# A change to a kernel

A Trainium2 kernel in raw Bass. Each change is traced through the code before it is run; then its result is given, and at the end why.

## The inputs

From the reference program:

~~~python
kernel_name = 'mk_early_fusion_embed_d1_tok_img768_r4_0c78fc'
~~~

The reference program's inputs, by name, type and shape:

~~~text
x: float32 [32, 64, 64, 3]
x_txt: int32 [32, 77]
itok_BS_0_99: int32 [32, 77]
itok_BS_1_36498: int32 [32, 77]
itok_BS_0_2047: int32 [32, 77]
fside_BS_concept_values: float32 [32, 77]
mask_BS_f1_0: float32 [32, 77]
mask_BS_i2_0: int32 [32, 77]
L0_tok_W: float32 [768, 192]
L0_tok_b: float32 [192]
L0_tok_pos_emb: float32 [16, 192]
L0_txt_concept_emb: float32 [12500, 192]
L0_txt_segment_emb: float32 [3, 192]
L0_txt_w_age: float32 [1, 16]
L0_txt_phi_age: float32 [1, 16]
L0_txt_merge_w: float32 [193, 192]
L0_txt_merge_b: float32 [192]
L0_txt_proj_w: float32 [240, 192]
L0_txt_proj_b: float32 [192]
L0_attn_W_Q: float32 [12, 192, 64]
L0_attn_b_Q: float32 [12, 64]
L0_attn_W_K: float32 [12, 192, 64]
L0_attn_b_K: float32 [12, 64]
L0_attn_W_V: float32 [12, 192, 64]
L0_attn_b_V: float32 [12, 64]
L0_attn_W_O: float32 [12, 64, 192]
L0_attn_b_O: float32 [192]
L0_ffn_ln1_g: float32 [192]
L0_ffn_ln1_b: float32 [192]
L0_ffn_qkv_w: float32 [192, 576]
L0_ffn_proj_w: float32 [192, 192]
L0_ffn_proj_b: float32 [192]
L0_ffn_ln2_g: float32 [192]
L0_ffn_ln2_b: float32 [192]
L0_ffn_gate_w: float32 [192, 8]
L0_ffn_gate_b: float32 [8]
L0_ffn_w1: float32 [8, 192, 768]
L0_ffn_b1: float32 [8, 768]
L0_ffn_w2: float32 [8, 768, 192]
L0_ffn_b2: float32 [8, 192]
~~~

## The kernel

This version passes the check below. Parts that the changes do not touch are left out, as marked.

~~~python
import math
from contextlib import ExitStack
import numpy as np
import concourse.bass as bass
from concourse import mybir
ALU = mybir.AluOpType
ACT = mybir.ActivationFunctionType
AX = mybir.AxisListType
F32 = mybir.dt.float32
I32 = mybir.dt.int32
F32R = mybir.dt.float32r
B, S_TXT, N_PATCH = 32, 77, 16
S = S_TXT + N_PATCH
D = 192
HALF = D // 2
VOCAB, N_SEG, T_EMB, MAX_POS = 12500, 3, 16, 512
HEADS, DH1, DH2 = 12, 64, 16
E, FF = 8, 768
EPS = 1e-5
NEG = -1e30
TT = 112
NT = B * S_TXT // TT
assert NT * TT == B * S_TXT
PEEL = 8
PATCH, IMG = 16, 64
KP = PATCH * PATCH * 3
# ... lines 27 to 29 left out
G = 4
NG = B // G
SL = 96
GT = G * SL
UH = 4
UN = HEADS // UH
PAIRS = HEADS * DH1 // 128
SIXES = 2
TOPK = 2
ROW = D + 2
REGION = -(-(B * S + 128) // 128) * 128
SLOTS = TOPK * B * S
NTILE = -(-SLOTS // 128) + E - 1 + (-(-SLOTS // 128) + E - 1) % 2
W_COLS = 2 * FF + FF // 128 * D + D
SPARE = NTILE - SLOTS // 128 + 1
XS_ROWS = E * REGION + SPARE * 128
Y_ROWS = SLOTS + (E + SPARE) * 128
LP, CJ = 124, 6
NP_ = B * S // (LP * CJ)
ROUTE = 28
ROUTE_SEL = 17
MAGIC = 1.5 * 2.0 ** 23
# ... lines 52 to 54 left out
def at_least(eng, sem, value):
    if not isinstance(value, int) or value > 0:
        eng.wait_ge(sem, value)
class Body:
    def __init__(self, n, i):
        self.n, self.i = n, i
        self.has_a, self.has_b, self.has_c, self.has_n = parts_of(n)
        self.fills, self.units = fills_of(n), units_of(n)
        self.steps = len(self.units) + LAG_PROJ + 2
        self.units_before = count_before(n, i, units_of, 1)
        self.fills_before = count_before(n, i, fills_of, 1) + 2
        self.bank_fills_before = count_before(n, i, fills_of, 2) + 1
    def fill(self, *label):
        k = self.fills.index(label)
        return k % 2, self.fills_before + k, self.bank_fills_before + k // 2
FIRST_FULL, LAST_FULL = 2, NG - 2
NORM_STEP = 4
LAG_T, LAG_PV, LAG_PROJ = 3, 4, 6
def parts_of(n):
    return n < NG, 1 <= n <= NG, n >= 2, n < NG - 1
def count_before(n, i, of, per):
    first = sum(len(of(m)) for m in range(n)) // per
    if isinstance(i, int):
        return first
    each = len(of(n)) // per
    return i * each + (first - n * each)
def units_of(n):
    a, b, _, _ = parts_of(n)
    return [(kind, g, u) for g in range(G) for u in range(UN) for kind, on in (("a", a), ("b", b)) if on]
def posts_of(n, step):
    units, found = units_of(n), []
    for lag in (LAG_PROJ + 1, LAG_PROJ):
        k = step - lag
        if 0 <= k < len(units) and units[k][2] == UN - 1:
            kind, g, _ = units[k]
            if lag == LAG_PROJ:
                found += [("zT", g, 0), ("zT", g, 1)] if kind == "a" else [("z2T", g)]
            else:
                found += [("wo", g)] if kind == "a" else [("pj", g)]
    if parts_of(n)[3] and step == len(units) + 1:
        found += [("nT", 0), ("nT", 1)]
    return found
def front_of(n):
    a, b, c, _ = parts_of(n)
    part = {"q": a, "k": a, "v": a, "yT": b, "q2": b, "k2": b, "v2": b, "h2T": c, "gate": c, "rank": c}
    f = [(w, k) for k in range(PAIRS) for w in ("q", "k")]
    f += [("v", 0, 0), ("v", 0, 1), ("h2T", 0), ("v", 1, 0), ("h2T", 1), ("v", 1, 1), ("yT", 0), ("v", 2, 0), ("yT", 1), ("v", 2, 1),
          ("gate",), ("v", 3, 0), ("q2", 0), ("k2", 0), ("v", 3, 1), ("q2", 1), ("k2", 1), ("v2", 0), ("v2", 1), ("rank",)]
    return [label for label in f if part[label[0]]]
def fills_of(n):
    return front_of(n) + [label for step in range(len(units_of(n)) + LAG_PROJ + 2) for label in posts_of(n, step)]
def program(nc, t, out):
    def dram(name, shape):
        return nc.dram_tensor(name, shape, F32, kind="Internal").ap()
    txt_d = dram("txt_d", [B * S_TXT, D])
    img_d = dram("img_d", [B * N_PATCH, D])
    ord_d = dram("ord_d", [B, S_TXT])
# ... lines 112 to 115 left out
    with ctx:
        scope = [ctx]
        def sb(name, shape, dt=F32):
            return scope[0].enter_context(nc.sbuf_tensor(name, shape, dt))
        def sem(name):
            return ctx.enter_context(nc.semaphore(name))
        banks = [ctx.enter_context(nc.psum_tensor(f"bank{k}", [128, 512], F32)) for k in range(8)]
# ... lines 123 to 147 left out
        earlier = sb("earlier", [SL, SL])
        head_rows = sb("head_rows", [HALF, HEADS // SIXES])
# ... lines 150 to 152 left out
        h_in = sb("h_in", [SL, G, D])
        nT = sb("nT", [HALF + 1, 2, GT])
        v1 = sb("v1", [SL, G, HEADS, DH1 + 1])
        k2bd = sb("k2bd", [HALF, HEADS, G, SL])
        v2 = sb("v2", [SL, G, HEADS, DH2 + 1])
# ... lines 158 to 176 left out
        n0 = sb("n0", [SL, G, D])
# ... lines 178 to 223 left out
        eT = sb("eT", [SL, 2, UH * SL])
# ... lines 225 to 230 left out
        rc = {n: sb(f"rc_{n}", [SL, G]) for n in ("m1", "i1", "m2", "i2", "gap", "ex", "den", "w1", "w2")}
# ... lines 232 to 247 left out
        moe_scope.close()
        s = {n: sem(n) for n in """vco_loaded tokens_loaded sine_rows_loaded text_w_loaded img_loaded
            order_chain order_stored order_loaded img_w_loaded img_sel_ready tok_staged tokT_done tok_ready ids_ready masks_ready arg_chain arg_ready sines_ready
            f1_cols_ready gathered_first gathered_rest ident_ready pool_chain pool_consts attn_pool_consts
            patchT_done patchT_out img_done img_ready img_stored
            f1_ready f1T_done f1T_ready merge_done blend_half merged sines_copied f2T_done f2T_ready feat_done gelu_done seg_chain text_ready
            text_stored0 text_stored1 attn_w_loaded attn_vec_ready qkv_w_loaded weights_split nT_hi
            h_loaded res_ready keep_ready n1pb_ready
            fill_done fill_free0 fill_free1 score_done score_out smax_done shifted exp_done et_done et_out pv_done zinv_done z_out
            r_ready r_stored route gap_ready ex_ready pos_ready rows_copied scattered runsum_ready counts_done tables
            tables_ready tails_stored0 tails_stored1 spare_stored zero_rows_ready attn_end moe_ones
            xt_loaded0 xt_loaded1 xt_loaded2 xt_loaded3 xT_done xT_ready up_done0 up_done1 w1_copied0 w1_copied1 hid_ready0 hid_ready1
            down_done y_biased y_ready y_stored0 y_stored1
            r_loaded0 r_loaded1 r_loaded2 r_loaded3 ya_loaded0 ya_loaded1 ya_loaded2 ya_loaded3 yb_loaded0 yb_loaded1
            last_chain last_out out_stored apart""".split()}
        for e in range(E):
            s[f"expert_loaded{e}"] = sem(f"expert_loaded{e}")
        for k in range(4):
            for n in ("stats", "mv", "var", "rstd", "norm"):
                s[f"ln{k}_{n}"] = sem(f"ln{k}_{n}")
        g_bank, s_bank, t_bank, z_bank = banks[0:2], banks[2:4], banks[4:6], banks[6:8]
        def patch_source(k):
            return t["x"][8 * k:8 * k + 8].rearrange("b (ph i) (pw j) c -> (b ph) pw i (j c)", i=PATCH, j=PATCH)
        def img_loads():
            return [(w_img[:], t["L0_tok_W"].rearrange("(c p) d -> p c d", p=128)),
                    (img_add[0:N_PATCH, :], t["L0_tok_pos_emb"]),
                    (img_add[N_PATCH:N_PATCH + 1, :], t["L0_tok_b"].unsqueeze(0))]
        def text_loads():
            pairs = [(w_merge[:, 0, :], t["L0_txt_merge_w"][0:C1, :]),
                     (w_merge[0:C1 - 1, 1, :], t["L0_txt_merge_w"][C1:D + 1, :]),
                     (w_merge[C1 - 1:C1, 1, :], t["L0_txt_merge_b"].unsqueeze(0)),
                     (w_feat[:, 0, :], t["L0_txt_proj_w"][0:C2, :]),
                     (w_feat[0:C2 - 2, 1, :], t["L0_txt_proj_w"][C2:, :]),
                     (w_feat[C2 - 2:C2 - 1, 1, :], t["L0_txt_proj_b"].unsqueeze(0)),
                     (w_feat[C2 - 1:C2, 1, :], t["L0_txt_proj_b"].unsqueeze(0))]
            pairs += [(seg_rows[:, k, :], t["L0_txt_segment_emb"][k:k + 1, :].broadcast_to([TT, D])) for k in range(N_SEG)]
            return pairs
# ... lines 285 to 301 left out
        def qkv_loads():
            pairs = [(wv[HALF:HALF + 1, 1, :], t["L0_attn_b_V"].rearrange("h e -> (h e)").unsqueeze(0))]
            for c in range(2):
                for to, name in ((wq, "L0_attn_W_Q"), (wk_, "L0_attn_W_K"), (wv, "L0_attn_W_V")):
                    pairs.append((to[0:HALF, c, :].rearrange("p (h e) -> p h e", h=HEADS), t[name][:, c * HALF:(c + 1) * HALF, :].rearrange("h d e -> d h e")))
            return pairs
        def expert_loads(e):
            cols = experts_w[:, e]
            return [(cols[0:HALF, 0:2 * FF].rearrange("p (c f) -> p c f", c=2), t["L0_ffn_w1"][e].rearrange("(c p) f -> p c f", p=HALF)),
                    (cols[HALF:HALF + 1, 0:2 * FF].rearrange("p (c f) -> p c f", c=2), t["L0_ffn_b1"][e:e + 1, :].unsqueeze(1).broadcast_to([1, 2, FF])),
                    (cols[:, 2 * FF:2 * FF + FF // 128 * D].rearrange("p (c d) -> p c d", d=D), t["L0_ffn_w2"][e].rearrange("(c p) d -> p c d", p=128)),
                    (cols[:, W_COLS - D:], t["L0_ffn_b2"][e:e + 1, :].broadcast_to([128, D]))]
        def expert_cols(e, first, count):
            return experts_w[:, bass.ds(e, 1), first:first + count].rearrange("p a b -> p (a b)")
        def text_steps(eng, step, before_drain=None):
            for k in range(PEEL):
                step(k // 2, k % 2)
            with eng.Fori(PEEL // 2, NT // 2) as i:
                for p in range(2):
                    step(i, p)
            for k in range(NT, NT + 6):
                if k == NT + 1 and before_drain:
                    before_drain()
                step(k // 2, k % 2)
        def tile_at(i, p, lag):
            if isinstance(i, int) and not 0 <= 2 * i + p - lag < NT:
                return None
            return i * 2 + (p - lag), (p - lag) % 2
        def attn_bodies(eng, body):
            for n in range(FIRST_FULL + 1):
                body(Body(n, n))
            with eng.Fori(FIRST_FULL + 1, LAST_FULL + 1) as i:
                body(Body(FIRST_FULL, i))
            for n in range(LAST_FULL + 1, NG + 2):
                body(Body(n, n))
        def expert_steps(eng, step):
            for k in range(E):
                step(k // 4, k % 4)
            with eng.Fori(E // 4, NTILE // 4) as i:
                for p in range(4):
                    step(i, p)
            for k in range(NTILE // 4 * 4, NTILE + 2):
                step(k // 4, k % 4)
        def xtile_at(i, p, lag):
            if isinstance(i, int) and not 0 <= 4 * i + p - lag < NTILE:
                return None
            return i * 4 + (p - lag), (p - lag) % 4
        def store_tails(eng, k):
            eng.wait_ge(s["tables_ready"], 1)
            eng.wait_ge(s["zero_rows_ready"], 1)
            for e in range(k, E, 2):
                row = eng.value_load(tail_row[0:1, e:e + 1], min_val=0, max_val=E * REGION - 128)
                eng.dma_start(xs_d[bass.ds(row, 128), :], zero_rows[:, e, :]).then_inc(s[f"tails_stored{k}"], 16)
        def copy_w1(eng, copy, h, i, p):
            if (at := xtile_at(i, p, -1)) is None:
                return
            tile, place = at
            if isinstance(tile, int) and tile < E:
                eng.wait_ge(s[f"expert_loaded{tile}"], 16 * len(expert_loads(tile)))
            now = eng.value_load(tile_expert[0:1, bass.ds(tile, 1)], min_val=0, max_val=E - 1)
            at_least(eng, s[f"up_done{h}"], tile - 1)
            half = slice(h * (FF // 2), (h + 1) * (FF // 2))
            copy(w1_now[:, place % 2, :, half], expert_cols(now, 0, 2 * FF)[0:HALF + 1].rearrange("p (c f) -> p c f", c=2)[:, :, half]).then_inc(s[f"w1_copied{h}"], 1)
        def half_count(i, p, lag):
            return i * 2 + (p - lag) // 2
        def evacuated(eng, b, *label):
            bank, _, before = b.fill(*label)
            eng.wait_ge(s[f"fill_free{bank}"], before + 1)
        def filled(eng, b, *label):
            bank, before, _ = b.fill(*label)
            eng.wait_ge(s["fill_done"], before + 1)
            return g_bank[bank], s[f"fill_free{bank}"]
        def wait_apart(eng, sem, value):
            at_least(eng, sem, value)
            if not isinstance(value, int):
                eng.sem_inc(s["apart"], 1)
# ... lines 378 to 380 left out
            def flat_tokens(a):
                return a.rearrange("b s -> (b s)").rearrange("(n k) -> n k", k=TT)
# ... lines 383 to 404 left out
            def load_h(g):
                at_least(sp, s["ln0_norm"], g * G)
                at_least(sp, s["res_ready"], g)
                sp.dma_start(h_in[0:N_PATCH, :, :], img_d.rearrange("(b s) d -> s b d", s=N_PATCH)[:, bass.ds(g * G, G), :]).then_inc(s["h_loaded"], 16)
                sp.dma_start(h_in[N_PATCH:S, :, :], txt_d.rearrange("(b s) d -> s b d", s=S_TXT)[:, bass.ds(g * G, G), :]).then_inc(s["h_loaded"], 16)
            def store_text(i, p):
                if (at := tile_at(i, p, 5)) is not None:
                    tile, par = at
                    sp.wait_ge(s["text_ready"], tile + 1)
                    sp.dma_start(txt_d[bass.ds(tile * TT, TT), :], txt_h[:, par, :]).then_inc(s[f"text_stored{par}"], 16)
            def load_first_group():
                sp.wait_ge(s["img_stored"], 64)
                for par in range(2):
                    sp.wait_ge(s[f"text_stored{par}"], 16 * (NT // 2 - 3))
                sp.wait_ge(s["attn_pool_consts"], 1)
                load_h(0)
# ... lines 421 to 423 left out
            def body(b):
                if b.has_n:
                    load_h(b.i + 1)
                if b.has_b:
                    g = b.i - 1
                    sp.wait_ge(s["r_ready"], (g + 1) * G)
                    sp.dma_start(r_d.rearrange("(b s) d -> s b d", s=S)[:, bass.ds(g * G, G), :], h_keep[0:S, :, :]).then_inc(s["r_stored"], 16)
# ... lines 431 to 434 left out
            def load_expert(e):
                for to, of in expert_loads(e):
                    sp.dma_start(to, of).then_inc(s[f"expert_loaded{e}"], 16)
            load_expert(0)
            load_expert(1)
            def pieces(a, k):
                return a.rearrange("(p j) d -> p j d", p=LP)[:, k * CJ:(k + 1) * CJ, :]
# ... lines 442 to 445 left out
            def load_tile(tile, place):
                row = sp.value_load(tile_row[0:1, bass.ds(tile, 1)], min_val=0, max_val=XS_ROWS - 128)
                sp.dma_start(xt[:, place, :], xs_d[bass.ds(row, 128), :]).then_inc(s[f"xt_loaded{place}"], 16)
            for k in range(2):
                load_tile(k, k)
            def load_ahead(i, p):
                if (at := xtile_at(i, p, -2)) is not None:
                    at_least(sp, s[f"y_stored{p % 2}"], half_count(i, p, 0) * 16)
                    load_tile(*at)
                if isinstance(i, int) and 4 * i + p + 2 < E:
                    load_expert(4 * i + p + 2)
# ... lines 457 to 470 left out
        def _(pool):
            links = [0]
            def link(ins):
                links[0] += 1
                ins.then_inc(s["pool_chain"], 1)
                pool.wait_ge(s["pool_chain"], links[0])
# ... lines 477 to 536 left out
            link(pool.memset(v1[:, :, :, DH1:DH1 + 1], 1.0))
            pool.memset(v2[:, :, :, DH2:DH2 + 1], 1.0).then_inc(s["attn_pool_consts"], 1)
            def power(k, g):
                pool.wait_ge(s[f"ln{k}_var"], g + 1)
                pool.tensor_tensor(lns[k]["rstd"][:], lns[k]["var"][:], neg_half[:], ALU.pow).then_inc(s[f"ln{k}_rstd"], 1)
            def next_residual(g):
                at_least(pool, s["ln1_norm"], g * G)
                at_least(pool, s["keep_ready"], g)
                pool.wait_ge(s["h_loaded"], (g + 1) * 32)
                pool.tensor_tensor(h_res[:], h_in[:], bo_row[:].unsqueeze(1).broadcast_to([SL, G, D]), ALU.add).then_inc(s["res_ready"], 1)
            power(0, 0)
            pool.wait_ge(s["attn_w_loaded"], 16 * len(attn_loads()))
# ... lines 549 to 552 left out
            def shift(b, k):
                if 0 <= k < len(b.units):
                    at = k % 4
                    pool.wait_ge(s["smax_done"], b.units_before + k + 1)
                    pool.tensor_tensor(score[:, at], score[:, at], smax[:, at].unsqueeze(2).broadcast_to([SL, UH, SL]),
                                       ALU.subtract).then_inc(s["shifted"], 1)
            def scatter(b, k):
                if b.has_c and k < TOPK * G:
                    g, choice = k // TOPK, k % TOPK
                    if k == 0:
                        pool.wait_ge(s["pos_ready"], b.i - 1)
                        wait_apart(pool, s["rows_copied"], b.i - 1)
                    pool.indirect_dma_start(out=xs_d, out_offset=bass.IndirectOffsetOnAxis(ap=posi[0:S, choice, g:g + 1], axis=0),
                                            in_=rows[0:S, choice, g, :], in_offset=None).then_inc(s["scattered"], 16)
            def residual_row(b, step):
                for label in posts_of(b.n, step):
                    if label[0] == "pj":
                        g = label[1]
                        evacuated(pool, b, "pj", g)
                        pool.tensor_tensor(h_keep[:, g], x2[:, g], h_keep[:, g], ALU.add).then_inc(s["r_ready"], 1)
            def body(b):
                for step in range(b.steps + 1):
                    if b.has_n and step == NORM_STEP + 1:
                        power(0, b.i + 1)
                    shift(b, step)
                    scatter(b, step)
                    residual_row(b, step - 1)
                if b.has_a:
                    power(1, b.i)
                if b.has_b:
                    power(3, b.i - 1)
                if b.has_a:
                    power(2, b.i)
                    evacuated(pool, b, "wo", G - 1)
                    if b.has_b:
                        wait_apart(pool, s["r_stored"], b.i * 16)
                    pool.tensor_copy(h_keep[:], h_res[:]).then_inc(s["keep_ready"], 1)
                    pool.tensor_tensor(n1_pb[:], n1[:], pb_row[:].unsqueeze(1).broadcast_to([SL, G, D]), ALU.add).then_inc(s["n1pb_ready"], 1)
                if b.has_b:
                    pool.wait_ge(s["ln3_norm"], b.i * G)
                    wait_apart(pool, s["scattered"], (b.i - 1) * (16 * TOPK * G))
                    pool.tensor_copy(rows[:, 1, :, 0:D], rows[:, 0, :, 0:D]).then_inc(s["rows_copied"], 1)
                if b.has_n:
                    next_residual(b.i + 1)
            attn_bodies(pool, body)
            def scatter_rows(i, p):
                if (at := xtile_at(i, p, 1)) is not None:
                    tile, place = at
                    wait_apart(pool, s["y_ready"], tile + 1)
                    pool.indirect_dma_start(out=y_d, out_offset=bass.IndirectOffsetOnAxis(ap=xt[:, place, D:D + 1].bitcast(I32), axis=0),
                                            in_=y_row[:, place % 2, :], in_offset=None).then_inc(s[f"y_stored{place % 2}"], 16)
            expert_steps(pool, scatter_rows)
        @block.scalar
        def _(act):
# ... lines 607 to 613 left out
            for k in range(4):
                for h in range(2):
                    act.wait_ge(s["patchT_done"], 2 * k + h + 1)
                    at_least(act, s["img_done"], k - 1)
                    act.copy(patchT[:, k % 2, 3 * h:3 * h + 3, :].rearrange("p a b -> p (a b)"), t_bank[h][:, 0:384]).then_inc(s["patchT_out"], 1)
                act.wait_ge(s["img_done"], k + 1)
                act.copy(img_h[:, k, :], banks[2 + k % 2][:, 0:D]).then_inc(s["img_ready"], 1)
            act.wait_ge(s["arg_ready"], 1)
            act.activation(turns[:], arg[:], ACT.Sin).then_inc(s["sines_ready"], 1)
            act.wait_ge(s["sines_ready"], 1)
            def text(i, p):
                if (at := tile_at(i, p, 0)) is not None:
# ... lines 626 to 633 left out
                    at_least(act, s["merged"], tile - 1)
                    act.copy(f1[:, par, :], f1all[:, bass.ds(tile, 1), :].rearrange("p a b -> p (a b)")).then_inc(s["f1_ready"], 1)
                    at_least(act, s["f2T_done"], tile - 1)
                    act.copy(f2[:, par, D:F2W - 2], turns[:, bass.ds(tile, 1), :].rearrange("p a b -> p (a b)")).then_inc(s["sines_copied"], 1)
                if (at := tile_at(i, p, 4)) is not None:
                    tile, par = at
# ... lines 640 to 642 left out
            def copy_nT(bank, pair):
                return act.copy(nT[0:HALF].bitcast(F32R)[:, :, pair * 2 * SL:(pair + 1) * 2 * SL].rearrange("p c (g t) -> p c g t", g=2),
                                bank[0:HALF, 0:4 * SL].rearrange("p (g c t) -> p c g t", g=2, c=2))
            def first_nT():
                act.wait_ge(s["attn_pool_consts"], 1)
                for pair in range(2):
                    act.wait_ge(s["fill_done"], pair + 1)
                    copy_nT(g_bank[pair], pair).then_inc(s["nT_hi"], 1)
            text_steps(act, text, first_nT)
            act.wait_ge(s["attn_vec_ready"], 1)
            for par in range(2):
                act.wait_ge(s[f"text_stored{par}"], 16 * (NT // 2))
            def body(b):
                for label in front_of(b.n):
                    what, k = label[0], label[-1]
                    if what == "q":
                        bank, free = filled(act, b, *label)
                        act.activation(qT[:, k, :], bank[:, 0:GT], ACT.Identity, bias=bq[:, k:k + 1], scale=DH1 ** -0.5).then_inc(free, 1)
                    elif what == "k":
                        bank, free = filled(act, b, *label)
                        for j in range(2):
                            ins = act.activation(kbd[64 * j:64 * j + 64, k, :, j, :], bank[64 * j:64 * j + 64, 0:GT].rearrange("p (g t) -> p g t", g=G),
                                                 ACT.Identity, bias=bk[64 * j:64 * j + 64, k:k + 1])
                        ins.then_inc(free, 1)
                    elif what == "v":
                        bank, free = filled(act, b, *label)
                        act.copy(v1[:, label[1], 6 * k:6 * k + 6, 0:DH1], bank[0:SL, 0:6 * DH1].rearrange("p (h e) -> p h e", h=6)).then_inc(free, 1)
                    elif what == "q2":
                        bank, free = filled(act, b, *label)
                        act.mul(q2T[:, k, :], bank[0:HALF, 0:GT], DH2 ** -0.5).then_inc(free, 1)
                    elif what == "k2":
                        bank, free = filled(act, b, *label)
                        for j in range(HEADS // SIXES):
                            ins = act.mul(k2bd[:, k * (HEADS // SIXES) + j].rearrange("p g t -> p (g t)"), bank[0:HALF, 0:GT], head_rows[:, j:j + 1])
                        ins.then_inc(free, 1)
                    elif what == "v2":
                        bank, free = filled(act, b, *label)
                        act.copy(v2[:, 2 * k:2 * k + 2, :, 0:DH2].rearrange("p g h e -> p (g h) e"),
                                 bank[0:SL, 0:2 * D].rearrange("p (h e) -> p h e", e=DH2)).then_inc(free, 1)
                if b.has_c:
                    act.wait_ge(s["gap_ready"], b.i - 1)
                    act.activation(rc["ex"][:], rc["gap"][:], ACT.Exp).then_inc(s["ex_ready"], 1)
                for step in range(b.steps):
                    k = step - LAG_T
                    if 0 <= k < len(b.units):
                        act.wait_ge(s["et_done"], b.units_before + k + 1)
                        at_least(act, s["pv_done"], b.units_before + k - 1)
                        act.copy(eT[:, k % 2, :], t_bank[k % 2][0:SL, 0:UH * SL]).then_inc(s["et_out"], 1)
                    k = step - LAG_T + 1
                    if 0 <= k < len(b.units):
                        act.wait_ge(s["shifted"], b.units_before + k + 1)
                        act.activation(score[:, k % 4], score[:, k % 4], ACT.Exp).then_inc(s["exp_done"], 1)
                    for label in posts_of(b.n, step):
                        if label[0] == "zT":
                            bank, free = filled(act, b, *label)
                            act.copy(z1T[:, 3 * label[2]:3 * label[2] + 3, :].rearrange("p a b -> p (a b)"), bank[:, 0:3 * SL]).then_inc(free, 1)
                        if label[0] == "z2T":
                            bank, free = filled(act, b, *label)
                            act.copy(z2T[:].rearrange("p a b -> p (a b)"), bank[0:HALF, 0:2 * SL]).then_inc(free, 1)
                        if label[0] == "nT":
                            bank, free = filled(act, b, *label)
                            copy_nT(bank, label[1]).then_inc(s["nT_hi"], 1)
            attn_bodies(act, body)
            store_tails(act, 1)
            act.wait_ge(s["attn_end"], 1)
            act.wait_ge(s["r_stored"], 16 * NG)
            def expert(i, p):
                tile = i * 4 + p
                copy_w1(act, act.copy, 1, i, p)
                if xtile_at(i, p, 0) is not None:
                    for h in range(2):
                        act.wait_ge(s[f"up_done{h}"], tile + 1)
                        at_least(act, s["down_done"], tile - 1)
                        act.activation(hidT[:, p % 2, h * (FF // 2):(h + 1) * (FF // 2)], banks[2 + h][:, 0:FF // 2], ACT.Gelu).then_inc(s[f"hid_ready{h}"], 1)
# ... lines 717 to 719 left out
        def _(dve):
# ... lines 721 to 742 left out
            def link(ins):
                chain[0] += 1
                ins.then_inc(s["arg_chain"], 1)
                dve.wait_ge(s["arg_chain"], chain[0])
# ... lines 747 to 764 left out
            def text(i, p):
                if (at := tile_at(i, p, 1)) is not None:
                    tile, par = at
                    dve.wait_ge(s["merge_done"], tile + 1)
                    if isinstance(i, int):
                        dve.wait_ge(s["masks_ready"], 2 + N_SEG)
                    dve.tensor_scalar(blend[:, par, :], banks[2 + par][0:TT, 0:D], keep[:, bass.ds(tile, 1), 0], None, ALU.mult).then_inc(s["blend_half"], 1)
                    dve.wait_ge(s["blend_half"], tile + 1)
                    at_least(dve, s["f2T_done"], tile - 1)
                    dve.scalar_tensor_tensor(f2[:, par, 0:D], f1[:, par, 0:D], keep[:, bass.ds(tile, 1), 1], blend[:, par, :], ALU.mult, ALU.add).then_inc(s["merged"], 1)
                if (at := tile_at(i, p, 0)) is not None:
                    tile, par = at
# ... lines 777 to 784 left out
                if (at := tile_at(i, p, 5)) is not None:
# ... lines 786 to 788 left out
                    for k in range(N_SEG):
# ... lines 790 to 793 left out
                        else:
                            ins.then_inc(s["text_ready"], 1)
            def stats_of(k, g, src):
                ln = lns[k]
                for j in range(G):
                    dve.bn_stats(ln["stats"][:, j], src[:, j]).then_inc(s[f"ln{k}_stats"], 1)
                wait_apart(dve, s[f"ln{k}_stats"], (g + 1) * G)
                for j in range(G):
                    dve.bn_aggr(ln["mv"][:, j], ln["stats"][:, j]).then_inc(s[f"ln{k}_mv"], 1)
                dve.wait_ge(s[f"ln{k}_mv"], (g + 1) * G)
                dve.tensor_scalar(ln["var"][:], ln["mv"][:, :, 1], EPS, None, ALU.add).then_inc(s[f"ln{k}_var"], 1)
            def normalise(k, g, dst, src):
                ln = lns[k]
                dve.wait_ge(s[f"ln{k}_rstd"], g + 1)
                for j in range(G):
                    dve.tensor_scalar(dst[:, j], src[:, j], ln["mv"][:, j, 0:1], ln["rstd"][:, j:j + 1], ALU.subtract, ALU.mult).then_inc(s[f"ln{k}_norm"], 1)
            def rest_nT(bank, pair, copies):
                dve.wait_ge(s["nT_hi"], copies)
                at = slice(pair * 2 * SL, (pair + 1) * 2 * SL)
                return dve.tensor_tensor(nT_lo[:].bitcast(F32R)[:, :, at].rearrange("p c (g t) -> p c g t", g=2),
                                         bank[0:HALF, 0:4 * SL].rearrange("p (g c t) -> p c g t", g=2, c=2),
                                         nT[0:HALF, :, at].rearrange("p c (g t) -> p c g t", g=2), ALU.subtract)
            def first_norm():
                dve.wait_ge(s["attn_w_loaded"], 16 * len(attn_loads()))
                dve.tensor_scalar(bq[:], bq[:], DH1 ** -0.5, None, ALU.mult).then_inc(s["attn_vec_ready"], 1)
                dve.wait_ge(s["attn_pool_consts"], 1)
                dve.wait_ge(s["h_loaded"], 32)
                stats_of(0, 0, h_in)
                normalise(0, 0, n0, h_in)
                for pair in range(2):
                    rest_nT(g_bank[pair], pair, pair + 1).then_inc(s[f"fill_free{pair}"], 1)
            text_steps(dve, text, first_norm)
            for par in range(2):
                dve.wait_ge(s[f"text_stored{par}"], 16 * (NT // 2))
            def affine_copy(bank, free, pair, dst, scale, shift):
                for c in range(2):
                    ins = dve.tensor_scalar(dst[:, c, pair * 2 * SL:(pair + 1) * 2 * SL].rearrange("p (g t) -> p g t", g=2),
                                            bank[0:HALF, 0:4 * SL].rearrange("p (g c t) -> p c g t", g=2, c=2)[:, c],
                                            scale[:, c:c + 1], shift[:, c:c + 1], ALU.mult, ALU.add)
                ins.then_inc(free, 1)
            wide3 = [SL, G, E]
            def bc(a):
                return a.unsqueeze(2).broadcast_to(wide3)
            def route(b):
                g, n = b.i - 2, [0]
                def link(ins):
                    n[0] += 1
                    ins.then_inc(s["route"], 1)
                    dve.wait_ge(s["route"], g * ROUTE + n[0])
                bank, free = filled(dve, b, "gate")
                ends = from_end[:].unsqueeze(1).broadcast_to(wide3)
                dve.tensor_tensor(rt["logit"][:], bank[0:SL, 0:G * E].rearrange("p (g e) -> p g e", g=G), gb_row[:].unsqueeze(1).broadcast_to(wide3), ALU.add).then_inc(free, 1)
                evacuated(dve, b, "gate")
                link(dve.tensor_reduce(rc["m1"][:], rt["logit"][:], AX.X, ALU.max))
                link(dve.tensor_tensor(rt["eq"][:], rt["logit"][:], bc(rc["m1"][:]), ALU.is_equal))
                link(dve.tensor_tensor(rt["mark"][:], rt["eq"][:], ends, ALU.mult))
                link(dve.tensor_reduce(rc["i1"][:], rt["mark"][:], AX.X, ALU.max))
                link(dve.tensor_tensor(rt["pick1"][:], bc(rc["i1"][:]), ends, ALU.is_equal))
                link(dve.scalar_tensor_tensor(rt["rest"][:], rt["pick1"][:], NEG, rt["logit"][:], ALU.mult, ALU.add))
                link(dve.tensor_reduce(rc["m2"][:], rt["rest"][:], AX.X, ALU.max))
                dve.tensor_tensor(rc["gap"][:], rc["m2"][:], rc["m1"][:], ALU.subtract).then_inc(s["gap_ready"], 1)
                link(dve.tensor_tensor(rt["eq"][:], rt["rest"][:], bc(rc["m2"][:]), ALU.is_equal))
                link(dve.tensor_tensor(rt["mark"][:], rt["eq"][:], ends, ALU.mult))
                link(dve.tensor_reduce(rc["i2"][:], rt["mark"][:], AX.X, ALU.max))
                link(dve.tensor_tensor(rt["pick2"][:], bc(rc["i2"][:]), ends, ALU.is_equal))
                link(dve.tensor_tensor(rt["sel"][:], rt["pick1"][:], rt["pick2"][:], ALU.add))
                link(dve.tensor_copy(rt["before"][:, 0], runsum[:]))
                for j in range(1, G):
                    link(dve.tensor_tensor(rt["before"][:, j], rt["before"][:, j - 1], rt["sel"][:, j - 1], ALU.add))
                link(dve.tensor_tensor(runsum[:], rt["before"][:, G - 1], rt["sel"][:, G - 1], ALU.add))
                dve.wait_ge(s["ex_ready"], g + 1)
                link(dve.tensor_scalar(rc["den"][:], rc["ex"][:], 1.0, None, ALU.add))
                link(dve.reciprocal(rc["w1"][:], rc["den"][:]))
                link(dve.tensor_tensor(rc["w2"][:], rc["ex"][:], rc["w1"][:], ALU.mult))
                at_least(dve, s["scattered"], g * (16 * TOPK * G))
                link(dve.tensor_copy(rows[:, 0, :, D + 1], rc["w1"][:]))
                link(dve.tensor_copy(rows[:, 1, :, D + 1], rc["w2"][:]))
                link(dve.tensor_copy(rows[:, :, :, D].bitcast(I32), dest0[:]))
                link(dve.tensor_scalar(dest0[:], dest0[:], float(G * S), None, ALU.add))
                bank, free = filled(dve, b, "rank")
                dve.tensor_tensor(rt["pos"][:], bank[0:SL, 0:G * E].rearrange("p (g e) -> p g e", g=G), base_row[0:SL].unsqueeze(1).broadcast_to(wide3), ALU.add).then_inc(free, 1)
                evacuated(dve, b, "rank")
                for k, pick in enumerate(("pick1", "pick2")):
                    link(dve.tensor_tensor(rt["at"][:], rt["pos"][:], rt[pick][:], ALU.mult))
                    link(dve.tensor_reduce(posf[:, k], rt["at"][:], AX.X, ALU.add))
                dve.tensor_copy(posi[:], posf[:]).then_inc(s["pos_ready"], 1)
                assert n[0] == ROUTE, n[0]
            def body(b):
                if b.has_c:
                    for pair in range(2):
                        affine_copy(*filled(dve, b, "h2T", pair), pair, h2T, g2col, b2col)
                if b.has_b:
                    for pair in range(2):
                        affine_copy(*filled(dve, b, "yT", pair), pair, yT, g1col, b1col)
                if b.has_c:
                    route(b)
                for step in range(b.steps):
                    if b.has_n and step == NORM_STEP:
                        dve.wait_ge(s["h_loaded"], (b.i + 2) * 32)
                        stats_of(0, b.i + 1, h_in)
                    if b.has_n and step == NORM_STEP + 3:
                        normalise(0, b.i + 1, n0, h_in)
                    k = step
                    if 0 <= k < len(b.units):
                        kind, g, u = b.units[k]
                        dve.wait_ge(s["score_done"], b.units_before + k + 1)
                        at_least(dve, s["et_done"], b.units_before + k - 3)
                        dve.tensor_tensor(score[:, k % 4].rearrange("p a b -> p (a b)"), s_bank[k % 2][0:SL, 0:UH * SL],
                                          (causal if kind == "a" else padded)[:].rearrange("p a b -> p (a b)"), ALU.add).then_inc(s["score_out"], 1)
                        dve.wait_ge(s["score_out"], b.units_before + k + 1)
                        dve.tensor_reduce(smax[:, k % 4], score[:, k % 4], AX.X, ALU.max).then_inc(s["smax_done"], 1)
                    k = step - LAG_PV
                    if 0 <= k < len(b.units):
# ... lines 907 to 912 left out
                        dst = (z1 if kind == "a" else z2)[:, g % 2, u * UH * w:(u + 1) * UH * w].rearrange("p (h e) -> p h e", h=UH)
                        dve.tensor_tensor(dst, z[:, :, 0:w], zinv[:, k % 2].unsqueeze(2).broadcast_to([SL, UH, w]), ALU.mult).then_inc(s["z_out"], 1)
                    for label in posts_of(b.n, step):
                        if label[0] == "wo":
                            g = label[1]
                            bank, free = filled(dve, b, *label)
                            if g == 0:
                                dve.wait_ge(s["res_ready"], b.i + 1)
                            dve.tensor_tensor(h_res[:, g], bank[0:SL, 0:D], h_res[:, g], ALU.add).then_inc(free, 1)
                        if label[0] == "pj":
                            g = label[1]
                            bank, free = filled(dve, b, *label)
                            if g == 0:
                                dve.wait_ge(s["n1pb_ready"], b.i)
                                at_least(dve, s["r_ready"], (b.i - 1) * G)
                            dve.tensor_tensor(x2[:, g], bank[0:SL, 0:D], n1_pb[:, g], ALU.add).then_inc(free, 1)
                        if label[0] == "nT":
                            bank, free = filled(dve, b, *label)
                            rest_nT(bank, label[1], (b.i + 1) * 2 + label[1] + 1).then_inc(free, 1)
                if b.has_a:
                    evacuated(dve, b, "wo", G - 1)
# ... lines 934 to 950 left out
            def link(ins):
                links[0] += 1
                ins.then_inc(s["tables"], 1)
                dve.wait_ge(s["tables"], links[0])
            link(dve.memset(tb["one"][:], 1.0))
            dve.wait_ge(s["counts_done"], 1)
            link(dve.tensor_copy(counts[:], s_bank[0][:, 0:E]))
            link(dve.tensor_tensor(tail_row[:], counts[0:1, :], base_row[0:1, :], ALU.add))
# ... lines 959 to 978 left out
            def features(tile, par):
                dve.wait_ge(s["xT_done"], tile + 1)
                at_least(dve, s["up_done1"], tile - 1)
                for c in range(2):
                    ins = dve.tensor_scalar(xT[0:HALF, par, c, :], banks[par][0:HALF, c * 128:(c + 1) * 128], g2col[:, c:c + 1], b2col[:, c:c + 1], ALU.mult, ALU.add)
                ins.then_inc(s["xT_ready"], 1)
            features(0, 0)
            copy_w1(dve, dve.tensor_copy, 0, -1, 3)
            def expert(i, p):
                if (at := xtile_at(i, p, -1)) is not None:
                    features(at[0], at[1] % 2)
                copy_w1(dve, dve.tensor_copy, 0, i, p)
                if (at := xtile_at(i, p, 1)) is not None:
                    tile, place = at
                    e = dve.value_load(tile_expert[0:1, bass.ds(tile, 1)], min_val=0, max_val=E - 1)
                    dve.wait_ge(s["down_done"], tile + 1)
                    dve.tensor_tensor(y_raw[:, place % 2, :], banks[6 + place % 2][:, 0:D], expert_cols(e, W_COLS - D, D), ALU.add).then_inc(s["y_biased"], 1)
                    dve.wait_ge(s["y_biased"], tile + 1)
                    at_least(dve, s[f"y_stored{place % 2}"], half_count(i, p, 1) * 16)
                    dve.tensor_scalar(y_row[:, place % 2, :], y_raw[:, place % 2, :], xt[:, place, D + 1:D + 2], None, ALU.mult).then_inc(s["y_ready"], 1)
# ... lines 999 to 1007 left out
        def _(pe):
# ... lines 1009 to 1062 left out
            def turn_pair(bank, src, pair):
                for j in range(2):
                    for c in range(2):
                        ins = pe.transpose(bank[0:HALF, (2 * j + c) * SL:(2 * j + c + 1) * SL], src[:, 2 * pair + j, c * HALF:(c + 1) * HALF], ident[0:SL, 0:SL])
                return ins
            def in_parts(to, products, first, last):
                for k, (a, b) in enumerate(products):
                    ins = pe.matmul(to, a.bitcast(F32R), b.bitcast(F32R), start=first and k == 0, stop=last and k == len(products) - 1)
                return ins
            def first_turns():
                pe.wait_ge(s["f1T_ready"], NT)
                pe.wait_ge(s["ln0_norm"], G)
                for pair in range(2):
                    turn_pair(g_bank[pair], n0, pair).then_inc(s["fill_done"], 1)
# ... lines 1077 to 1082 left out
            def open_fill(b, *label, reads=()):
                bank, _, before = b.fill(*label)
                pe.wait_ge(s[f"fill_free{bank}"], before)
                others = [other for other in reads if b.fill(*other)[0] != bank]
                if others:
                    evacuated(pe, b, *others[-1])
                return g_bank[bank]
            def body(b):
                for label in front_of(b.n):
# ... lines 1092 to 1134 left out
                    else:
                        pe.wait_ge(s["route"], (b.i - 2) * ROUTE + ROUTE_SEL)
                        bank = open_fill(b, *label)
                        pe.matmul(bank[0:SL, 0:G * E], earlier[:], rt["sel"][:].rearrange("p a b -> p (a b)"), start=True, stop=False)
                        ins = pe.matmul(bank[0:SL, 0:G * E], ones_first[:, 0:SL], rt["before"][:].rearrange("p a b -> p (a b)"), start=False, stop=True)
                    ins.then_inc(s["fill_done"], 1)
                for step in range(b.steps):
                    k = step
                    if k < len(b.units):
# ... lines 1144 to 1146 left out
                                evacuated(pe, b, *(("v2", last) if b.has_b else ("v", G - 1, last)))
                        at_least(pe, s["score_out"], b.units_before + k - 1)
                        bank = s_bank[k % 2]
                        if kind == "a":
                            for j in range(2):
                                c = 2 * u + j
                                ins = pe.matmul(bank[0:SL, j * 2 * SL:(j + 1) * 2 * SL], qT[:, c, g * SL:(g + 1) * SL],
                                                kbd[:, c, g].rearrange("p a b -> p (a b)"), start=True, stop=True)
                        else:
                            for c in range(SIXES):
                                first, end = max(u * UH, c * 6), min((u + 1) * UH, (c + 1) * 6)
                                if first < end:
                                    ins = pe.matmul(bank[0:SL, (first - u * UH) * SL:(end - u * UH) * SL], q2T[:, c, g * SL:(g + 1) * SL],
                                                    k2bd[:, first:end, g, :], start=True, stop=True)
                        ins.then_inc(s["score_done"], 1)
                    k = step - LAG_T
                    if 0 <= k < len(b.units):
                        pe.wait_ge(s["exp_done"], b.units_before + k + 1)
                        at_least(pe, s["et_out"], b.units_before + k - 1)
# ... lines 1166 to 1177 left out
                    for label in posts_of(b.n, step):
# ... lines 1179 to 1195 left out
                        else:
                            for c in range(2):
                                ins = pe.matmul(bank[0:SL, 0:D], z2T[:, c, :], wp2[:, c, :], start=c == 0, stop=c == 1)
                        ins.then_inc(s["fill_done"], 1)
            attn_bodies(pe, body)
            pe.wait_ge(s["route"], NG * ROUTE)
            pe.matmul(s_bank[0][:, 0:E], ones_first[:], runsum[:], start=True, stop=True).then_inc(s["counts_done"], 1)
            pe.wait_ge(s["moe_ones"], 2)
            def turn_rows(tile, place, loads):
                pe.wait_ge(s[f"xt_loaded{place}"], loads * 16)
                at_least(pe, s["xT_ready"], tile - 1)
                for c in range(2):
                    ins = pe.transpose(banks[place % 2][0:HALF, c * 128:(c + 1) * 128], xt[:, place, c * HALF:(c + 1) * HALF], ident[:])
                ins.then_inc(s["xT_done"], 1)
# ... lines 1210 to 1236 left out
_INS = """x x_txt itok_BS_0_99 itok_BS_1_36498 itok_BS_0_2047 fside_BS_concept_values mask_BS_f1_0 mask_BS_i2_0 L0_tok_W L0_tok_b
# ... lines 1238 to 1241 left out
def kernel(**inputs):
# ... lines 1243 to 1248 left out
    def give(name, a):
        arrays[f"in_{name}"] = a
        args[name] = nc.dram_tensor(f"in_{name}", a.shape, _mybir.dt.from_np(a.dtype), kind="ExternalInput").ap()
# ... lines 1252 to 1258 left out
    out = nc.dram_tensor("out_0", (B, S, D), _mybir.dt.float32, kind="ExternalOutput").ap()
# ... lines 1260 to 1263 left out
~~~

## The check

Each version is built for the chip and then run in the instruction-level simulator with its race detector on. The run must end, and the outputs must be finite and agree with the reference within bounds. A version can fail by a data race, a semaphore race, a deadlock, NaN or inf, wrong values, a read of memory that it has not written, or a refusal by the build. The simulator fills memory that was never written with NaN and refuses most reads of bytes that still belong to an earlier tile.

## Change 1, to the kernel above

~~~diff
--- before.py
+++ after.py
@@ -68,7 +68,6 @@
         k = self.fills.index(label)
         return k % 2, self.fills_before + k, self.bank_fills_before + k // 2
 FIRST_FULL, LAST_FULL = 2, NG - 2
-NORM_STEP = 4
 LAG_T, LAG_PV, LAG_PROJ = 3, 4, 6
 def parts_of(n):
     return n < NG, 1 <= n <= NG, n >= 2, n < NG - 1
@@ -99,7 +98,7 @@
     part = {"q": a, "k": a, "v": a, "yT": b, "q2": b, "k2": b, "v2": b, "h2T": c, "gate": c, "rank": c}
     f = [(w, k) for k in range(PAIRS) for w in ("q", "k")]
     f += [("v", 0, 0), ("v", 0, 1), ("h2T", 0), ("v", 1, 0), ("h2T", 1), ("v", 1, 1), ("yT", 0), ("v", 2, 0), ("yT", 1), ("v", 2, 1),
-          ("gate",), ("v", 3, 0), ("q2", 0), ("k2", 0), ("v", 3, 1), ("q2", 1), ("k2", 1), ("v2", 0), ("v2", 1), ("rank",)]
+          ("gate",), ("v", 3, 0), ("q2", 0), ("k2", 0), ("v", 3, 1), ("q2", 1), ("rank",), ("k2", 1), ("v2", 0), ("v2", 1)]
     return [label for label in f if part[label[0]]]
 def fills_of(n):
     return front_of(n) + [label for step in range(len(units_of(n)) + LAG_PROJ + 2) for label in posts_of(n, step)]
@@ -254,7 +253,7 @@
             text_stored0 text_stored1 attn_w_loaded attn_vec_ready qkv_w_loaded weights_split nT_hi
             h_loaded res_ready keep_ready n1pb_ready
             fill_done fill_free0 fill_free1 score_done score_out smax_done shifted exp_done et_done et_out pv_done zinv_done z_out
-            r_ready r_stored route gap_ready ex_ready pos_ready rows_copied scattered runsum_ready counts_done tables
+            r_ready r_stored route gap_ready ex_ready k2_placed0 k2_placed1 pos_ready rows_copied scattered runsum_ready counts_done tables
             tables_ready tails_stored0 tails_stored1 spare_stored zero_rows_ready attn_end moe_ones
             xt_loaded0 xt_loaded1 xt_loaded2 xt_loaded3 xT_done xT_ready up_done0 up_done1 w1_copied0 w1_copied1 hid_ready0 hid_ready1
             down_done y_biased y_ready y_stored0 y_stored1
@@ -571,9 +570,14 @@
                         evacuated(pool, b, "pj", g)
                         pool.tensor_tensor(h_keep[:, g], x2[:, g], h_keep[:, g], ALU.add).then_inc(s["r_ready"], 1)
             def body(b):
+                if b.has_n:
+                    power(0, b.i + 1)
+                if b.has_b:
+                    evacuated(pool, b, "k2", 0)
+                    wide_k = [HALF, HEADS // SIXES, GT]
+                    pool.tensor_tensor(k2bd[:, 0:HEADS // SIXES].rearrange("p h g t -> p h (g t)"), eT[:, 0, :].unsqueeze(1).broadcast_to(wide_k),
+                                       head_rows[:].unsqueeze(2).broadcast_to(wide_k), ALU.mult).then_inc(s["k2_placed0"], 1)
                 for step in range(b.steps + 1):
-                    if b.has_n and step == NORM_STEP + 1:
-                        power(0, b.i + 1)
                     shift(b, step)
                     scatter(b, step)
                     residual_row(b, step - 1)
@@ -655,6 +659,9 @@
             def body(b):
                 for label in front_of(b.n):
                     what, k = label[0], label[-1]
+                    if label == (("q2", 1) if b.has_b else ("rank",)) and b.has_c:
+                        act.wait_ge(s["gap_ready"], b.i - 1)
+                        act.activation(rc["ex"][:], rc["gap"][:], ACT.Exp).then_inc(s["ex_ready"], 1)
                     if what == "q":
                         bank, free = filled(act, b, *label)
                         act.activation(qT[:, k, :], bank[:, 0:GT], ACT.Identity, bias=bq[:, k:k + 1], scale=DH1 ** -0.5).then_inc(free, 1)
@@ -672,18 +679,20 @@
                         act.mul(q2T[:, k, :], bank[0:HALF, 0:GT], DH2 ** -0.5).then_inc(free, 1)
                     elif what == "k2":
                         bank, free = filled(act, b, *label)
-                        for j in range(HEADS // SIXES):
-                            ins = act.mul(k2bd[:, k * (HEADS // SIXES) + j].rearrange("p g t -> p (g t)"), bank[0:HALF, 0:GT], head_rows[:, j:j + 1])
-                        ins.then_inc(free, 1)
+                        act.copy(eT[:, k, :], bank[0:HALF, 0:GT]).then_inc(free, 1)
                     elif what == "v2":
                         bank, free = filled(act, b, *label)
                         act.copy(v2[:, 2 * k:2 * k + 2, :, 0:DH2].rearrange("p g h e -> p (g h) e"),
                                  bank[0:SL, 0:2 * D].rearrange("p (h e) -> p h e", e=DH2)).then_inc(free, 1)
-                if b.has_c:
-                    act.wait_ge(s["gap_ready"], b.i - 1)
-                    act.activation(rc["ex"][:], rc["gap"][:], ACT.Exp).then_inc(s["ex_ready"], 1)
+                if b.has_b:
+                    evacuated(act, b, "k2", 1)
+                    for j in range(HEADS // SIXES):
+                        ins = act.mul(k2bd[:, HEADS // SIXES + j].rearrange("p g t -> p (g t)"), eT[:, 1, :], head_rows[:, j:j + 1])
+                    ins.then_inc(s["k2_placed1"], 1)
                 for step in range(b.steps):
                     k = step - LAG_T
+                    if k == 0 and b.has_b:
+                        act.wait_ge(s["k2_placed0"], b.i)
                     if 0 <= k < len(b.units):
                         act.wait_ge(s["et_done"], b.units_before + k + 1)
                         at_least(act, s["pv_done"], b.units_before + k - 1)
@@ -879,6 +888,11 @@
                 dve.tensor_copy(posi[:], posf[:]).then_inc(s["pos_ready"], 1)
                 assert n[0] == ROUTE, n[0]
             def body(b):
+                if b.has_n:
+                    dve.wait_ge(s["h_loaded"], (b.i + 2) * 32)
+                    stats_of(0, b.i + 1, h_in)
+                    dve.wait_ge(s["fill_done"], b.fills_before)
+                    normalise(0, b.i + 1, n0, h_in)
                 if b.has_c:
                     for pair in range(2):
                         affine_copy(*filled(dve, b, "h2T", pair), pair, h2T, g2col, b2col)
@@ -888,11 +902,6 @@
                 if b.has_c:
                     route(b)
                 for step in range(b.steps):
-                    if b.has_n and step == NORM_STEP:
-                        dve.wait_ge(s["h_loaded"], (b.i + 2) * 32)
-                        stats_of(0, b.i + 1, h_in)
-                    if b.has_n and step == NORM_STEP + 3:
-                        normalise(0, b.i + 1, n0, h_in)
                     k = step
                     if 0 <= k < len(b.units):
                         kind, g, u = b.units[k]
@@ -1153,6 +1162,8 @@
                                 ins = pe.matmul(bank[0:SL, j * 2 * SL:(j + 1) * 2 * SL], qT[:, c, g * SL:(g + 1) * SL],
                                                 kbd[:, c, g].rearrange("p a b -> p (a b)"), start=True, stop=True)
                         else:
+                            if (g, u) in ((0, 0), (0, 1)):
+                                pe.wait_ge(s[f"k2_placed{u}"], b.i)
                             for c in range(SIXES):
                                 first, end = max(u * UH, c * 6), min((u + 1) * UH, (c + 1) * 6)
                                 if first < end:
~~~

### Trace

1. The hunks.
- `NORM_STEP` is removed.
- `front_of`: `("rank",)` moves ahead of `("k2", 1)`, changing the fill order on `g_bank`.
- New semaphores `k2_placed0`, `k2_placed1`.
- Pool body: `power(0, b.i + 1)` moves to the top; a new `tensor_tensor` writes `k2bd[:, 0:6]` from `eT[:, 0, :]` and `head_rows`.
- Act: the Exp of `rc["gap"]` moves into the front loop.
- Act: a "k2" fill is copied to `eT[:, k, :]`; after the front, six muls write `k2bd[:, 6:12]` from `eT[:, 1, :]`; a wait on `k2_placed0` at `k == 0`.
- DVE: `stats_of`/`normalise` of ln0 move to the body top, with a wait on `fill_done`.
- PE: waits on `k2_placed{u}` before "b" scores of (0,0), (0,1).

2. Shapes and legality. SL = HALF = 96 and UH*SL = GT = 384, so `eT[:, k, :]` is [96, 384], matching `bank[0:HALF, 0:GT]`. `k2bd[:, 0:6]` with `(g t)` merged is [96, 6, 384], equal to `wide_k`. All Pool operands are SBUF. No new SBUF tensor is declared.

3. Fill banks. Full body (n=2): q/k pairs take 0..11; then v00 12, v01 13, h2T0 14, v10 15, h2T1 16, v11 17, yT0 18, v20 19, yT1 20, v21 21, gate 22, v30 23, q2-0 24, k2-0 25, v31 26, q2-1 27, rank 28, k2-1 29, v2-0 30, v2-1 31. Both k2 fills are on bank 1. Body 1 (no c): yT0 16, v20 17, yT1 18, v21 19, v30 20, q2-0 21, k2-0 22, v31 23, q2-1 24, k2-1 25, v2 26, 27, as before. Body 8 (b, c): h2T 0,1, yT 2,3, gate 4, q2-0 5, k2-0 6, q2-1 7, rank 8, k2-1 9, v2 10, 11. All engines take counts from `b.fill`; the totals per body are unchanged.

4. Does moving "rank" deadlock? PE at rank waits `route >= (b.i-2)*28 + 17`. Links up to the `runsum` link number 7+5+1+3+1 = 17, all before `dve.wait_ge(s["ex_ready"], g + 1)`. Rank (28) needs bank 0 freed from v31 (26) by Act. Act issues the Exp before q2-1, after v31, waiting `gap_ready`, which DVE gives after gate (22). No cycle. DVE frees rank only after `scattered >= g*128`; Pool issued those scatters in the previous body. Fill 30 waits on that and completes. Body 9 has only h2T, gate, rank: the Exp fires at label `("rank",)`, once, waiting `gap_ready >= 8`. Body 2 waits 1, which `route` with g=0 supplies.

5. Early ln0: deadlock? DVE in body i waits `h_loaded >= (i+2)*32`. `load_h(i+1)` needs `ln0_norm >= (i+1)*4`, supplied in body i-1, and `res_ready >= i+1`, from `next_residual(i)` at the end of Pool's body i-1. That end depends on `ln3_norm`, `scattered`, `r_stored`, all from DVE's body i-1 or earlier; the SP store `r_d` of body i-1 precedes `load_h` of body i. For i=0, the first residual sits in left-out lines 549 to 552. Pool's `power(0, i+1)` waits `ln0_var >= i+2`, given by DVE at its top, and DVE then waits `ln0_rstd`. The chain runs forward.

6. Does `normalise` overwrite `n0` under the nT transposes? Body 0: `fills_before` = 2, the two `first_turns` fills. Body i: `fill_done >= b.fills_before` covers all earlier fills, the nT fills of body i-1 included. The readers of the new `n0`, the nT fills late in body i, wait in left-out lines 1179 to 1195. `h_in` reloads wait `ln0_norm >= g*G`. `rstd` is rewritten after `ln0_var`, which follows waits DVE took after the previous normalise, and `load_h` observed `ln0_norm` before `h_loaded`; this closes it.

7. Does Act's copy into `eT[:, k]` hit a PV read of the previous body? Act waits `fill_done` for the k2 fill, a PE increment issued after all previous-body PV matmuls. The Trainium skill (TensorE: Matmul & The Clock Gate) states matmuls complete in program order. The PV lines themselves (1166 to 1177) are left out. The earlier Act writes of `eT` were consumed by those PV matmuls after `et_out`, so the write-after-write is ordered through PE.

8. Reads of the staged k2. Pool waits `evacuated(pool, b, "k2", 0)`, incremented by Act's copy itself. Act waits `evacuated(act, b, "k2", 1)` before its muls, closing the same-engine read. Can the count be met by another increment? Each bank's frees are serialized by `open_fill`, so value before+1 belongs to that fill.

9. Writes of `k2bd` against previous-body score matmuls: ordered through `fill_done` to Act, then `fill_free` to Pool. Readers: u=0 reads heads 0..3 after `k2_placed0 >= b.i`; u=1 reads 4..5 and 6..7 after `k2_placed1 >= b.i`; later units follow on PE. Bodies 1..8 each increment once, so `b.i` is exact. `ins.then_inc` is on the last mul of Act's FIFO queue.

10. Reuse of `eT[:, 0]` by unit 0: `act.wait_ge(s["k2_placed0"], b.i)` at `k == 0` precedes the copy; Pool's read is done.

11. Reuse of `eT[:, 1]` by unit 1: Act's copy at k=1 overwrites what the six muls read, on the same engine. Act never waits `k2_placed1` directly. It waits `et_done >= units_before + 2`. Is that increment behind `k2_placed1`? Full body units: (a,0,0), (b,0,0), (a,0,1), (b,0,1). PE step 3 waits `k2_placed1` for unit 3; the transpose of unit 1 is at step 4 (k = step − 3), after that wait, and increments `et_done` to units_before+2. Body 1 has the same units. Body 8: units (b,0,0), (b,0,1); the wait falls at step 1, earlier still. The order passes through PE.

12. Moved Exp: `rc["ex"]` write versus DVE's earlier reads is behind `gap_ready`, which follows the links of the previous route. `rc["gap"]` is rewritten in the next route after `ex_ready` was awaited. Closed.

13. Pool stalls at its top until k2-0 is copied. Does the front need Pool work of the same body? `n1pb_ready`, `power(1..3)` and `rows_copied` come from the previous body's end; `scatter` of this body waits `pos_ready` after rank and follows the Pool multiply. PE's step-1 wait on `k2_placed0` needs only that multiply. The PE line `evacuated(pe, b, *(("v2", last) ...` names the last front fill; its condition is left out, as are the front matmuls and their `reads=` (1092 to 1134).

14. Values: copy then multiply by `head_rows[p, j]` gives the same fp32 products as the old direct mul.

15. Weighing. No printed line leaves an unordered access or a cycle. The riskiest new access is Act's unit-1 overwrite of `eT[:, 1]`, closed by `pe.wait_ge(s[f"k2_placed{u}"], b.i)` ahead of the `et_done` that Act awaits. Remaining risk lies in left-out PE lines. The forecast is a pass.

Verdict before the run: it passes the check (chance of passing: 72 in 100).

### Result

The version passed the check.

## Why change 1 passed

A near version failed with a data race:

~~~text
PsumBankConflict: PSUM bank conflict (core 0): Activation READ(bank0) and the earlier DVE READ(bank0) both use PSUM bank 0, partitions 0-31, and nothing orders them: the earlier instruction is DVE instruction #309 and engine Activation is only synchronized with DVE instructions through #306.
[cut]
~~~

From that version to this one (the hunks that bear on the fault; 2 others are left out):

~~~diff
--- before.py
+++ after.py
@@ -574,4 +573,9 @@
                 if b.has_n:
                     power(0, b.i + 1)
+                if b.has_b:
+                    evacuated(pool, b, "k2", 0)
+                    wide_k = [HALF, HEADS // SIXES, GT]
+                    pool.tensor_tensor(k2bd[:, 0:HEADS // SIXES].rearrange("p h g t -> p h (g t)"), eT[:, 0, :].unsqueeze(1).broadcast_to(wide_k),
+                                       head_rows[:].unsqueeze(2).broadcast_to(wide_k), ALU.mult).then_inc(s["k2_placed0"], 1)
                 for step in range(b.steps + 1):
                     shift(b, step)
@@ -676,15 +680,18 @@
                     elif what == "k2":
                         bank, free = filled(act, b, *label)
-                        for j in range(SHARE):
-                            if j == SHARE - 1:
-                                act.wait_ge(s["k2_shared"], (b.i - 1) * SIXES + k + 1)
-                            ins = act.mul(k2bd[:, k * (HEADS // SIXES) + j].rearrange("p g t -> p (g t)"), bank[0:HALF, 0:GT], head_rows[:, j:j + 1])
-                        ins.then_inc(free, 1)
+                        act.copy(eT[:, k, :], bank[0:HALF, 0:GT]).then_inc(free, 1)
                     elif what == "v2":
                         bank, free = filled(act, b, *label)
                         act.copy(v2[:, 2 * k:2 * k + 2, :, 0:DH2].rearrange("p g h e -> p (g h) e"),
                                  bank[0:SL, 0:2 * D].rearrange("p (h e) -> p h e", e=DH2)).then_inc(free, 1)
+                if b.has_b:
+                    evacuated(act, b, "k2", 1)
+                    for j in range(HEADS // SIXES):
+                        ins = act.mul(k2bd[:, HEADS // SIXES + j].rearrange("p g t -> p (g t)"), eT[:, 1, :], head_rows[:, j:j + 1])
+                    ins.then_inc(s["k2_placed1"], 1)
                 for step in range(b.steps):
                     k = step - LAG_T
+                    if k == 0 and b.has_b:
+                        act.wait_ge(s["k2_placed0"], b.i)
                     if 0 <= k < len(b.units):
                         act.wait_ge(s["et_done"], b.units_before + k + 1)
@@ -837,10 +844,4 @@
             def bc(a):
                 return a.unsqueeze(2).broadcast_to(wide3)
-            def share_k2(b, k):
-                if b.has_b:
-                    bank, _ = filled(dve, b, "k2", k)
-                    for j in range(SHARE, HEADS // SIXES):
-                        ins = dve.tensor_scalar(k2bd[:, k * (HEADS // SIXES) + j].rearrange("p g t -> p (g t)"), bank[0:HALF, 0:GT], head_rows[:, j:j + 1], None, ALU.mult)
-                    ins.then_inc(s["k2_shared"], 1)
             def route(b):
                 g, n = b.i - 2, [0]
@@ -870,5 +871,4 @@
                     link(dve.tensor_tensor(rt["before"][:, j], rt["before"][:, j - 1], rt["sel"][:, j - 1], ALU.add))
                 link(dve.tensor_tensor(runsum[:], rt["before"][:, G - 1], rt["sel"][:, G - 1], ALU.add))
-                share_k2(b, 0)
                 dve.wait_ge(s["ex_ready"], g + 1)
                 link(dve.tensor_scalar(rc["den"][:], rc["ex"][:], 1.0, None, ALU.add))
@@ -887,5 +887,4 @@
                     link(dve.tensor_reduce(posf[:, k], rt["at"][:], AX.X, ALU.add))
                 dve.tensor_copy(posi[:], posf[:]).then_inc(s["pos_ready"], 1)
-                share_k2(b, 1)
                 assert n[0] == ROUTE, n[0]
             def body(b):
@@ -903,7 +902,4 @@
                 if b.has_c:
                     route(b)
-                else:
-                    for k in range(SIXES):
-                        share_k2(b, k)
                 for step in range(b.steps):
                     k = step
@@ -1167,4 +1163,6 @@
                                                 kbd[:, c, g].rearrange("p a b -> p (a b)"), start=True, stop=True)
                         else:
+                            if (g, u) in ((0, 0), (0, 1)):
+                                pe.wait_ge(s[f"k2_placed{u}"], b.i)
                             for c in range(SIXES):
                                 first, end = max(u * UH, c * 6), min((u + 1) * UH, (c + 1) * 6)
~~~

The delicate point is who reads a "k2" fill out of PSUM. The near version split that work: DVE's `share_k2` and Act's `act.mul` loop both waited only on `filled(...)`, and Act waited `k2_shared` only `if j == SHARE - 1`. Its muls before that last one read `bank[0:HALF, 0:GT]` unordered against DVE's `tensor_scalar` reads; the value of `SHARE` is not printed. In body 1 `("k2", 0)` is fill 22, bank 0, which fits "Activation READ(bank0) and the earlier DVE READ(bank0)"; DVE #309 is likely one of those reads.

The rule stands in the message and in the Trainium skill (PSUM — Partial Sum Buffer): two engines on one bank and quadrant at once collide, reads against reads included, and colliding readers mostly get wrong data.

Here `act.copy(eT[:, k, :], bank[0:HALF, 0:GT]).then_inc(free, 1)` is the one printed reader of that fill, as Act's six muls were in the original kernel. The sharing moves to SBUF, with new hazards on `eT`. `evacuated(pool, b, "k2", 0)` and `evacuated(act, b, "k2", 1)` order the reads; `act.wait_ge(s["k2_placed0"], b.i)` guards reuse of `eT[:, 0]`; PE's wait on `k2_placed1` precedes the `et_done` that Act awaits before rewriting `eT[:, 1]`. No chip run is shown.

The trace in hindsight. The forecast was right. Steps 7 to 11 decided it by closing each new access to `eT` and `k2bd`; the fill indices of step 3 and the 17 links of step 4 recount correctly. No step that the verdict rests on is false, though step 5 credits `scattered` and `r_stored` to DVE, where Pool's scatters and SP's store raise them. The trace never stated that the k2 bank has a single reading engine, the property the near version lacked, though step 8 implies it. Steps 5, 6, 7, 11 and 13 rested on left-out lines: the first residual, the wait before the nT fills, the PV matmuls, the transposes that increment `et_done`, and the front's `reads=`. The simulator pass settles those doubts for the checker only.

To carry over. When the evacuation of a PSUM fill is split between engines, check that every read of that bank by one engine is ordered against every read by the other in the same quadrant, not just the last. When the data is staged in a reused SBUF buffer instead, trace a semaphore chain from the staged readers to the buffer's next writer.
